# A change to a kernel

A Trainium2 kernel in Tile for eight cores. Each change is traced through the code before it is run; then its result is given, and at the end why.

## The inputs

From the reference program:

~~~python
kernel_name = 'mk_recurrent_d1_jaxref_r4_6bab86'
~~~

The reference program's inputs, by name, type and shape, before any split over the cores:

~~~text
L0_attn_x: bfloat16 [2, 2048, 256]
L0_attn_in_proj_w: bfloat16 [1024, 256]
L0_attn_conv_w: bfloat16 [512, 4]
L0_attn_conv_b: bfloat16 [512]
L0_attn_x_proj_w: bfloat16 [48, 512]
L0_attn_dt_proj_w: bfloat16 [512, 16]
L0_attn_dt_proj_b: bfloat16 [512]
L0_attn_A_log: bfloat16 [512, 16]
L0_attn_D: bfloat16 [512]
L0_attn_out_proj_w: bfloat16 [256, 512]
L0_attn_mlp_w1: bfloat16 [1024, 256]
L0_attn_mlp_w2: bfloat16 [256, 1024]
L0_ffn_gate_w: bfloat16 [256, 8]
L0_ffn_gate_b: bfloat16 [8]
L0_ffn_w1: bfloat16 [8, 256, 1024]
L0_ffn_b1: bfloat16 [8, 1024]
L0_ffn_w2: bfloat16 [8, 1024, 256]
L0_ffn_b2: bfloat16 [8, 256]
~~~

## The kernel

This version passes the check below. Parts that the changes do not touch are left out, as marked.

~~~python
import numpy as np
import ml_dtypes
import concourse.bass as bass
from concourse import mybir
BF = mybir.dt.bfloat16
F32 = mybir.dt.float32
ACT = mybir.ActivationFunctionType
ALU = mybir.AluOpType
NJ = 4
TB = 64
TC = 512
EPS_LN = 1e-5
EPS_RMS = 1.1920929e-07
# ... lines 14 to 16 left out
def _constants():
    ident = np.eye(128)
# ... lines 19 to 27 left out
        mask[d, m % 4, m // 4] = -1.0
        imask[d, d // 32] = 1.0
    ones = np.ones((128, 128))
    parts = [ident, ones, sel.reshape(128, -1), mask.reshape(128, -1), imask]
    return np.concatenate(parts, axis=1).astype(ml_dtypes.bfloat16)
def kernel(tc, ins, outs):
    nc = tc.nc
    out = outs[0]
    g = lambda n: ins["L0_" + n]
    x_d = g("attn_x")
    V, S, G, T = nc.vector, nc.scalar, nc.gpsimd, nc.tensor
    cst_np = _constants()
    cst_d = nc.inline_tensor(cst_np, name="cst_tab")
    hm_np = np.ones((8, 24, 1), np.float32)
    hm_np[0, 0:6] = 0.0
    hm_d = nc.inline_tensor(hm_np, name="halo_tab")
    from contextlib import ExitStack
    es = ExitStack()
    with es:
        W = es.enter_context(tc.sbuf_pool(name="w", bufs=1))
        K = es.enter_context(tc.sbuf_pool(name="keep", bufs=1))
        H = es.enter_context(tc.sbuf_pool(name="head", bufs=2))
        M = es.enter_context(tc.sbuf_pool(name="scan", bufs=2))
        P = es.enter_context(tc.psum_pool(name="mm", bufs=3))
        AE = es.enter_context(tc.psum_pool(name="pe", bufs=2))
        PY = es.enter_context(tc.psum_pool(name="py", bufs=1))
        es.enter_context(tc.manual_schedule())
        def mmps(shape, dt=F32):
            return P.tile(shape, dt, name="mm", tag="mm")
        S.preload_act_table_set("natural_log_exp_and_others")
        xt = K.tile([128, NJ, 256], BF, name="xt")
        xv = x_d.rearrange("b (j u) c -> b u j c", j=NJ)
        cw = W.tile([128, 4, 5], BF, name="cw")
        nc.sync.dma_start(out=cw[:, :, 0:4], in_=g("attn_conv_w").rearrange("(k p) c -> p k c", p=128))
        nc.sync.dma_start(out=cw[:, :, 4:5], in_=g("attn_conv_b").rearrange("(k p o) -> p k o", p=128, o=1))
        pid = nc.sync.partition_id()
        for b in range(2):
            nc.sync.dma_start(out=xt[b * TB:(b + 1) * TB, 0:1, :], in_=xv[b, bass.ds(pid * TB, TB), 0:1, :])
        xh0 = K.tile([6, 256], BF, name="xh0")
        xhr = K.tile([18, 256], BF, name="xhr")
        off0 = (pid * TB + (TC - 3)) % TC
        for b in range(2):
            nc.sync.dma_start(out=xh0[b * 3:b * 3 + 3, :], in_=x_d[b, bass.ds(off0, 3), :])
        cst = W.tile([128, 420], BF, name="cst")
        nc.scalar.dma_start(out=cst[:], in_=cst_d[:, :])
        ident = cst[:, 0:128]
        ones = cst[:, 128:256]
        sel = cst[:, 256:384].rearrange("p (j m) -> p j m", j=4)
        maskj = cst[:, 384:416]
        imask = cst[:, 416:420]
        stage = W.tile([128, 7168], BF, name="stage", tag="stage")
        win_n = stage[:, 0:2048].rearrange("p (a b) -> p a b", a=8)
        winv = g("attn_in_proj_w").rearrange("(k p) c -> p k c", p=128)
        nc.scalar.dma_start(out=win_n[:, 0:4, :], in_=winv[:, 0:4, :])
        hmask = K.tile([6, 1], F32, name="hmask")
        nc.sync.dma_start(out=hmask[:], in_=hm_d[bass.ds(pid, 1), 0:6, :].rearrange("a p o -> (a p) o"))
        xpw_n = W.tile([48, 512], BF, name="xpw_n")
        nc.scalar.dma_start(out=xpw_n[:], in_=g("attn_x_proj_w")[:, :])
        dtw_n = W.tile([128, 4, 16], BF, name="dtw_n")
        nc.gpsimd.dma_start(out=dtw_n[:], in_=g("attn_dt_proj_w").rearrange("(k p) c -> p k c", p=128))
        dtw = W.tile([17, 512], BF, name="dtw")
        nc.gpsimd.dma_start(out=dtw[16:17, :], in_=g("attn_dt_proj_b").rearrange("(o d) -> o d", o=1))
        alog = W.tile([128, 16], BF, name="alog")
        nc.gpsimd.dma_start(out=alog[:], in_=g("attn_A_log")[:, :])
        nc.sync.dma_start(out=win_n[:, 4:8, :], in_=winv[:, 4:8, :])
        for b in range(2):
            nc.sync.dma_start(out=xt[b * TB:(b + 1) * TB, 1:NJ, :], in_=xv[b, bass.ds(pid * TB, TB), 1:NJ, :])
        for j in range(1, NJ):
            for b in range(2):
                r0 = ((j - 1) * 2 + b) * 3
                nc.sync.dma_start(out=xhr[r0:r0 + 3, :], in_=x_d[b, bass.ds(pid * TB + (j * TC - 3), 3), :])
        gww = W.tile([128, 2, 8], BF, name="gww")
        nc.gpsimd.dma_start(out=gww[:], in_=g("ffn_gate_w").rearrange("(k p) e -> p k e", p=128))
        gb = W.tile([128, 8], BF, name="gb")
        nc.gpsimd.dma_start(out=gb[:], in_=g("ffn_gate_b").rearrange("(o e) -> o e", o=1).to_broadcast([128, 8]))
        Dv = W.tile([128, 4], BF, name="Dv")
        nc.gpsimd.dma_start(out=Dv[:].unsqueeze(2), in_=g("attn_D").rearrange("(k p o) -> p k o", p=128, o=1))
        b1n = W.tile([64, 128], BF, name="b1n")
        b2p = W.tile([128, 256], BF, name="b2p")
        V.memset(b2p[:], 0.0)
# ... lines 108 to 113 stand in the diff
            nc.sync.dma_start(out=w1[e][:], in_=g("ffn_w1")[e].rearrange("(k p) h -> p k h", p=128))
            nc.sync.dma_start(out=w2[e][:], in_=g("ffn_w2")[e].rearrange("(k p) d -> p k d", p=128))
# ... lines 116 to 146 stand in the diff
        def win_half(h):
            ps = mmps([128, 2, 512], BF)
            for k in range(2):
                for m in range(4):
                    T.transpose(ps[:, k, m * 128:(m + 1) * 128], win_n[:, 4 * h + m, k * 128:(k + 1) * 128], ident)
            S.copy(winT[:, 0, h * 512:(h + 1) * 512], ps[:, 0, :])
            (V.tensor_copy if h == 0 else S.copy)(winT[:, 1, h * 512:(h + 1) * 512], ps[:, 1, :])
        def diag_part(eng, m):
            eng.tensor_tensor(
                diag[:, 5 * m:5 * m + 5, :], ident.unsqueeze(1).to_broadcast([128, 5, 128]),
                cw[:, m, :].unsqueeze(2).to_broadcast([128, 5, 128]), ALU.mult)
        diag_part(G, 2)
# ... lines 159 to 172 stand in the diff
            T.transpose(ps[:, k, 0:128], xrn[:, k * 128:(k + 1) * 128], ident)
            T.transpose(ps[:, k, 128:134], xhn[0:6, k * 128:(k + 1) * 128], ident[0:6, 0:6])
        for k in range(2):
            S.copy(xr[:, 0, k, :, 0:3], ps[:, k, 128:134].rearrange("p (b u) -> p b u", b=2))
        V.tensor_copy(xr[:, 0, :, :, 3:], ps[:, :, 0:128].rearrange("p k (b u) -> p k b u", b=2))
        xpd = W.tile([128, 4, 16], BF, name="xpd")
        xpB = W.tile([128, 4, 128], BF, name="xpB")
        xpC = W.tile([128, 4, 128], BF, name="xpC")
        aex = W.tile([128, 16], F32, name="aex")
        acol = W.tile([128, 4, 4], F32, name="acol")
        b1c = W.tile([128, 64], F32, name="b1c")
        def prep1():
            ps = mmps([128, 4, 48], BF)
            for m in range(4):
                T.transpose(ps[:, m, :], xpw_n[:, m * 128:(m + 1) * 128], ident[0:48, 0:48])
            S.copy(xpd[:], ps[:, :, 0:16])
            for t, o in ((xpB, 16), (xpC, 32)):
                (S.copy if o == 16 else V.tensor_copy)(
                    t[:].rearrange("p m (c s) -> p m c s", c=8),
                    ps[:, :, o:o + 16].unsqueeze(2).to_broadcast([128, 4, 8, 16]))
            ps = mmps([16, 512], BF)
            for m in range(4):
                T.transpose(ps[:, m * 128:(m + 1) * 128], dtw_n[:, m, :], ident)
            S.copy(dtw[0:16, :], ps[:])
        def prep1b():
            S.activation(aex[:], alog[:], ACT.Exp)
            WA = H.tile([128, 4, 128], F32, name="WA", tag="e_h")
            V.tensor_tensor(
                WA[:].rearrange("p j (c s) -> p (j c) s", c=8),
                aex[:].unsqueeze(1).to_broadcast([128, 32, 16]),
                maskj.unsqueeze(2).to_broadcast([128, 32, 16]), ALU.mult)
            im = W.tile([128, 4], F32, name="im")
            V.tensor_copy(im[:], imask)
            ps = mmps([128, 4, 4])
            for jj in range(4):
                T.matmul(ps[:, jj, :], WA[:, jj, :], im[:], start=True, stop=True)
            V.tensor_copy(acol[:], ps[:])
        def sigm(pool, hps, n, tag):
            e = pool.tile([128, n], F32, name="e_" + tag)
            S.activation(e[:], hps, ACT.Exp, scale=-1.0)
# ... lines 213 to 297 stand in the diff
            for h in range(2):
                ps = mmps([128, 2, 2 * (TB + 3)])
                for mm in range(2):
                    m = 2 * h + mm
                    for k in range(2):
                        T.matmul(ps[:, mm, :], winT[:, k, m * 128:(m + 1) * 128],
                                 xr[:, j, k, :, :].rearrange("p b u -> p (b u)"), start=k == 0, stop=k == 1)
                (V.tensor_copy if first and h else S.copy)(
                    xp[:, 2 * h:2 * h + 2, :, :].rearrange("p m b u -> p m (b u)"), ps[:])
                if not first:
                    yield
            ps = mmps([128, 4, 128])
            for m in range(4):
                for k in range(4):
                    T.matmul(ps[:, m, :].rearrange("p (b u) -> p b u", b=2), diag[:, m * 5 + k, :], xp[:, m, :, k:k + TB], start=k == 0, stop=False)
                T.matmul(ps[:, m, :], diag[:, m * 5 + 4, :], ones, start=False, stop=True)
                if m == 1:
                    yield
            xc = H.tile([128, 4, 128], BF, name="xc")
            cps = ps[:].rearrange("p m t -> p (m t)")
            e = sigm(H, cps, 512, "h")
            if first:
                prep1()
            yield
            V.tensor_tensor(xc[:].rearrange("p m t -> p (m t)"), cps, e[:], ALU.mult)
            yield
            ps = mmps([128, 3, 128])
            for i, (wt, mo) in enumerate(((xpd, 16), (xpB, 128), (xpC, 128))):
                for m in range(4):
                    T.matmul(ps[0:mo, i, :], wt[:, m, :], xc[:, m, :], start=m == 0, stop=m == 3)
            dtl = H.tile([17, 128], BF, name="dtl")
            G.memset(dtl[:], 1.0)
            (V.tensor_copy if first else S.copy)(dtl[0:16, :], ps[0:16, 0, :])
            snd = H.tile([128, 2, 4, 4, TB], BF, name="snd", bufs=1)
            yield
            ps2 = mmps([128, 4, 128])
            for m in range(4):
                T.matmul(ps2[:, m, :], dtw[:, m * 128:(m + 1) * 128], dtl[:], start=True, stop=True)
            if first:
                prep1b()
            for b in range(2):
                S.copy(snd[:, b, :, 2:4, :],
                       ps[:, 1:3, b * TB:(b + 1) * TB].unsqueeze(1).to_broadcast([128, 4, 2, TB]))
            yield
            psf = ps2[:].rearrange("p m t -> p (m t)")
            av = H.tile([128, 512], F32, name="av", tag="e_h")
            S.activation(av[:], psf, ACT.Exp)
            (V if first else G).tensor_scalar(av[:], av[:], 1e15, None, ALU.min)
            yield
            S.activation(av[:], av[:], ACT.Ln, bias=1.0)
            yield
            V.tensor_tensor(snd[:, :, :, 0, :], ps2[:].rearrange("p q (b u) -> p b q u", b=2),
                            av[:].rearrange("p (q b u) -> p b q u", q=4, b=2), ALU.max)
            V.tensor_tensor(snd[:, :, :, 1, :], snd[:, :, :, 0, :], xc[:].rearrange("p q (b u) -> p b q u", b=2), ALU.mult)
            yield
            R[j] = M.tile([128, 8, 4, TB], BF, name="R", bufs=3)
# ... lines 354 to 372 stand in the diff
        du = [None] * NJ
        DR, AT, HT = {}, {}, {}
        yps = {}
        def load_du(j):
            du[j] = M.tile([128, 2, 512], BF, name="du")
            V.tensor_copy(du[j][:].rearrange("p k (r u) -> p k r u", r=8),
                          R[j][:, :, 0:2, :].rearrange("p r k u -> p k r u"))
        def load_dr(n):
            if n >= NQ:
                return
            j, jj = divmod(n, 4)
            if jj == 0:
                load_du(j)
            DR[n] = M.tile([128, 4, 2, 512], BF, name="DR", bufs=4)
            for i in range(4):
                r0 = 32 * i + jj
                nc.sync.dma_start(out=DR[n][:, i, :, :],
                                  in_=du[j][r0:r0 + 29:4, :, :].unsqueeze(1).to_broadcast([8, 16, 2, 512]))
        def bmul(n, eng):
            if n >= NQ:
                return
            j = n // 4
            v = DR[n][:, :, 1, :].rearrange("p i (r u) -> p i r u", r=8)
            eng.tensor_tensor(v, v, R[j][:, :, 2, :].unsqueeze(1).to_broadcast([128, 4, 8, TB]), ALU.mult)
        def expo(n, i):
            if n >= NQ:
                return
            at = M.tile([128, 512], F32, name="at", bufs=5)
            S.activation(at[:], DR[n][:, i, 0, :], ACT.Exp, scale=acol[:, n % 4, i:i + 1])
            AT[n, i] = at
        def scan1(n, i):
            j, jj = divmod(n, 4)
            if i == 0:
                HT[n] = M.tile([128, 4, 512], BF, name="ht", bufs=3)
            init = 0.0 if j == 0 else hprev[jj][:, i:i + 1]
            V.tensor_tensor_scan(HT[n][:, i, :], AT.pop((n, i))[:], DR[n][:, i, 1, :], init, ALU.mult, ALU.add)
        def vmul(n, eng):
            j, jj = divmod(n, 4)
            ht = HT[n]
            if j < NJ - 1:
                cy = M.tile([128, 4], F32, name=f"cy{jj}")
                V.tensor_copy(cy[:], ht[:, :, 511])
                hprev[jj] = cy
            v = ht[:].rearrange("p i (r u) -> p i r u", r=8)
            eng.tensor_tensor(v, v, R[j][:, :, 3, :].unsqueeze(1).to_broadcast([128, 4, 8, TB]), ALU.mult)
        def red(n):
            j, jj = divmod(n, 4)
            if jj == 0:
                yps[j] = PY.tile([128, 512], F32, name="yp")
            for i in range(4):
                T.matmul(yps[j][32 * i:32 * i + 32, :], sel[:, jj, :], HT[n][:, i, :], start=jj == 0, stop=jj == 3)
            if jj == 3:
                ys = M.tile([128, 8, TB], BF, name="ys")
                S.copy(ys[:].rearrange("p r u -> p (r u)"), yps[j][:])
                exchange(Y[j][:], ys[:], "R p S f -> S p R f", False, "b")
        woT = W.tile([128, 4, 256], BF, name="woT")
        m1T = W.tile([128, 2, 1024], BF, name="m1T")
        m2T = W.tile([128, 8, 256], BF, name="m2T")
        def load2():
            nc.sync.dma_start(out=wo_n, in_=g("attn_out_proj_w").rearrange("(k p) c -> p k c", p=128))
            nc.sync.dma_start(out=m1_n, in_=g("attn_mlp_w1").rearrange("(k p) c -> p k c", p=128))
            nc.sync.dma_start(out=m2_n, in_=g("attn_mlp_w2").rearrange("(k p) c -> p k c", p=128))
        def prep2():
            ps = mmps([128, 4, 256], BF)
# ... lines 437 to 443 stand in the diff
                for m in range(8):
                    T.transpose(ps[:, m * 128:(m + 1) * 128], m1_n[:, m, k * 128:(k + 1) * 128], ident)
                S.copy(m1T[:, k, :], ps[:])
                yield
            for h in range(2):
                ps = mmps([128, 4, 256], BF)
                for mm in range(4):
# ... lines 451 to 457 stand in the diff
            acc = PY.tile([128, NJ, 256], F32, name="acc")
            for tt in range(NJ):
                T.matmul(acc[:, tt, :], gwT[:, tt, :], b2p[:], start=tt % 2 == 0, stop=False, skip_group_check=True)
            pend, cur, mix = [], [None, None], []
            def second():
                hd, e, hb = pend.pop(0)
                if hb == 0:
                    for p in range(2):
                        cur[p] = AE.tile([128, 2, 256], F32, name="ae")
                for tt in range(NJ):
                    T.matmul(cur[tt // 2][:, tt % 2, :], hd[:, tt * 128:(tt + 1) * 128], w2[e][:, hb, :],
                             start=hb == 0 and tt % 2 == 0, stop=hb == 7, skip_group_check=True)
                if hb == 7:
                    dg = H.tile([128, NJ, 128], BF, name="dg")
                    G.tensor_tensor(dg[:], ident.unsqueeze(1).to_broadcast([128, NJ, 128]),
                                    gw[:, :, e:e + 1].to_broadcast([128, NJ, 128]), ALU.mult)
                    oe = H.tile([128, NJ, 256], BF, name="oe")
                    for p in range(2):
                        S.copy(oe[:, 2 * p:2 * p + 2, :], cur[p][:])
                    mix.append((dg, oe, e))
                    if e + 3 < 8:
                        load_expert(e + 3)
            def mixin():
                dg, oe, e = mix.pop(0)
                for tt in range(NJ):
                    T.matmul(acc[:, tt, :], dg[:, tt, :], oe[:, tt, :], start=False, stop=e == 7, skip_group_check=True)
            for e in range(8):
                for hb in range(8):
                    ps = mmps([128, 512])
                    for k in range(2):
                        T.matmul(ps[:], w1[e][:, k, hb * 128:(hb + 1) * 128],
                                 xnT[:, k, :, :].rearrange("p a t -> p (a t)"), start=k == 0, stop=k == 1)
                    hd = H.tile([128, 512], BF, name="hd", bufs=4)
                    S.activation(hd[:], ps[:], ACT.Relu, bias=b1c[:, e * 8 + hb:e * 8 + hb + 1])
                    pend.append((hd, e, hb))
                    if len(pend) > 2:
                        second()
                    if hb == 5 and mix:
                        mixin()
                    yield
            while pend:
                second()
# ... lines 500 to 516 stand in the diff
                T.matmul(ps[:], yg[:, m, :, :].rearrange("p b u -> p (b u)"), woT[:, m, :], start=m == 0, stop=m == 3)
            x1 = x1s[j]
            V.tensor_tensor(x1[:], ps[:], xn[:, j, :], ALU.add)
            yield
# ... lines 521 to 533 stand in the diff
            x1T = H.tile([128, 2, 128], BF, name="x1T")
            yield
            (V.tensor_copy if last else S.copy)(x1T[:], ps[:])
            hm = H.tile([128, 8, 128], BF, name="hm")
            pend = []
            for h in range(2):
                ps = mmps([128, 4, 128])
                for i in range(4):
                    m = h * 4 + i
# ... lines 543 to 551 stand in the diff
                T.matmul(ps[:], hm[:, m, :], m2T[:, m, :], start=m == 0, stop=m == 7)
            yield
            V.tensor_tensor(x1[:], x1[:], ps[:], ALU.add)
            yield
        def final(j0, n):
            ob = H.tile([128, n, 256], BF, name=f"ob{n}", bufs=1)
            for i in range(n):
                j = j0 + i
                x1 = x1s[j]
                E = V if n == 1 else G
                E.tensor_tensor(x1[:], x1[:], gs[:, j, :], ALU.mult)
                E.tensor_tensor(ob[:, i, :], x1[:], xt[:, j, :], ALU.add)
            og = W.tile([128, 8, n, 256], BF, name=f"og{n}", tag="stage" if n > 1 else "og1")
            exchange(og[:].rearrange("p r n c -> p r (n c)"), ob[:].rearrange("p n c -> p (n c)"), "R p f -> S p R f", True, "c")
            for i in range(n):
                j = j0 + i
                for b in range(2):
                    nc.sync.dma_start(
                        out=out[b, j * TC:(j + 1) * TC, :].rearrange("(r u) c -> u r c", r=8),
                        in_=og[b * TB:(b + 1) * TB, :, i, :])
        def run(gen):
# ... lines 573 to 619 stand in the diff
                if i == 2:
# ... lines 621 to 639 stand in the diff
        run(ca)
        final(0, 3)
        run(tail(3))
        final(3, 1)
~~~

## The check

Each version is built for the chip and then run in the instruction-level simulator with its race detector on. The run must end, and the outputs must be finite and agree with the reference within bounds. A version can fail by a data race, a semaphore race, a deadlock, NaN or inf, wrong values, a read of memory that it has not written, or a refusal by the build. The simulator fills memory that was never written with NaN and refuses most reads of bytes that still belong to an earlier tile. Tile gives a tile its slot at its first write; tiles of one tag take their slots in the order in which the code first writes them, while other ready work may be reordered; a deadlock over slots is found when the kernel is built.

## Change 1, to the kernel above

~~~diff
--- before.py
+++ after.py
@@ -108,6 +108,7 @@
         nc.sync.dma_start(out=b1n[:], in_=g("ffn_b1").rearrange("e (h p) -> (e h) p", p=128))
         nc.sync.dma_start(out=b2p[0:8, :], in_=g("ffn_b2")[:, :])
         w1, w2 = [None] * 8, [None] * 8
+        I32 = mybir.dt.int32
         def load_expert(e):
             w1[e] = W.tile([128, 2, 1024], BF, name="w1", bufs=3)
             w2[e] = W.tile([128, 8, 256], BF, name="w2", bufs=3)
@@ -116,31 +117,27 @@
         wo_n = stage[:, 2048:3072].rearrange("p (a b) -> p a b", a=2)
         m1_n = stage[:, 3072:5120].rearrange("p (a b) -> p a b", a=8)
         m2_n = stage[:, 5120:7168].rearrange("p (a b) -> p a b", a=2)
-        def stats(src, n, mv, i):
+        def stats(src, n, i):
             st = K.tile([n, 6], F32, name="st", bufs=2)
             V.bn_stats(st[0:n, :], src)
-            V.bn_aggr(mv[0:n, i, :], st[0:n, :])
-        def rstd(mv, rr):
-            V.tensor_scalar(rr[:, :, 0], mv[:, :, 1], EPS_LN, None, ALU.add)
-            V.tensor_scalar(rr[:, :, 1], mv[:, :, 1], 1.0 + EPS_RMS, EPS_RMS * EPS_LN, ALU.mult, ALU.add)
-            f = rr[:].rearrange("p a b -> p (a b)")
+            V.bn_aggr(mvA[0:n, i, :], st[0:n, :])
+        def rstd(lo, hi):
+            V.tensor_scalar(rrA[:, lo:hi, 0], mvA[:, lo:hi, 1], EPS_LN, None, ALU.add)
+            V.tensor_scalar(rrA[:, lo:hi, 1], mvA[:, lo:hi, 1], 1.0 + EPS_RMS, EPS_RMS * EPS_LN, ALU.mult, ALU.add)
+            f = rrA[:, lo:hi, :].rearrange("p a b -> p (a b)")
             S.activation(f, f, ACT.Ln)
             S.activation(f, f, ACT.Exp, scale=-0.5)
-        mv0 = K.tile([128, 2, 2], F32, name="mv0")
-        rr0 = K.tile([128, 2, 2], F32, name="rr0")
-        mvr = K.tile([128, 4, 2], F32, name="mvr")
-        rrr = K.tile([128, 4, 2], F32, name="rrr")
-        V.memset(mv0[:], 1.0)
-        V.memset(mvr[:], 1.0)
-        mean = [mv0[:, 0, 0:1]] + [mvr[:, i, 0:1] for i in range(3)]
-        rs1 = [rr0[:, 0, 0:1]] + [rrr[:, i, 0:1] for i in range(3)]
-        rs2 = [rr0[:, 0, 1:2]] + [rrr[:, i, 1:2] for i in range(3)]
+        mvA = K.tile([128, 6, 2], F32, name="mvA")
+        rrA = K.tile([128, 6, 2], F32, name="rrA")
+        V.memset(mvA[:], 1.0)
+        mean = [mvA[:, 1 + j, 0:1] for j in range(NJ)]
+        rs1 = [rrA[:, 1 + j, 0:1] for j in range(NJ)]
+        rs2 = [rrA[:, 1 + j, 1:2] for j in range(NJ)]
         xr = K.tile([128, NJ, 2, 2, TB + 3], BF, name="xr")
         xn = K.tile([128, NJ, 256], BF, name="xn")
-        lgr = K.tile([128, NJ, 8], F32, name="lgr")
+        lgr = K.tile([128, NJ + 1, 8], F32, name="lgr")
         xnT = K.tile([128, 2, NJ, 128], BF, name="xnT")
-        zs = K.tile([128, NJ, 4, 128], BF, name="zs")
-        xdz = K.tile([128, NJ, 4, 128], BF, name="xdz")
+        xd = K.tile([128, NJ, 4, 128], BF, name="xd")
         R = [None] * NJ
         winT = W.tile([128, 2, 1024], BF, name="winT")
         diag = W.tile([128, 20, 128], BF, name="diag")
@@ -159,14 +156,14 @@
         diag_part(G, 3)
         diag_part(V, 0)
         diag_part(V, 1)
-        stats(xt[:, 0, :], 128, mv0, 0)
-        stats(xh0[:], 6, mv0, 1)
-        rstd(mv0, rr0)
-        V.tensor_mul(rr0[0:6, 1, 1:2], rr0[0:6, 1, 1:2], hmask[:])
+        stats(xt[:, 0, :], 128, 1)
+        stats(xh0[:], 6, 0)
+        rstd(0, 2)
+        V.tensor_mul(rrA[0:6, 0, 1:2], rrA[0:6, 0, 1:2], hmask[:])
         xrn = H.tile([128, 256], BF, name="xrn")
         V.tensor_scalar(xrn[:], xt[:, 0, :], mean[0], rs2[0], ALU.subtract, ALU.mult)
         xhn = K.tile([18, 256], BF, name="xhn")
-        V.tensor_scalar(xhn[0:6, :], xh0[:], mv0[0:6, 1, 0:1], rr0[0:6, 1, 1:2], ALU.subtract, ALU.mult)
+        V.tensor_scalar(xhn[0:6, :], xh0[:], mvA[0:6, 0, 0:1], rrA[0:6, 0, 1:2], ALU.subtract, ALU.mult)
         win_half(0)
         ps = mmps([128, 2, 128 + 8], BF)
         for k in range(2):
@@ -213,85 +210,86 @@
             S.activation(e[:], e[:], ACT.Ln, bias=1.0)
             S.activation(e[:], e[:], ACT.Exp, scale=-1.0)
             return e
-        def silu(pool, o, hps, n, tag):
-            e = sigm(pool, hps, n, tag)
-            V.tensor_tensor(o, hps, e[:], ALU.mult)
+        def silu2(o, hps):
+            e = H.tile([128, 512], F32, name="e_t", tag="e_h")
+            S.activation(e[:], hps, ACT.Tanh, scale=0.5)
+            V.scalar_tensor_tensor(o, e[:], 1.0, hps, ALU.add, ALU.mult)
         def exchange(dst, src, pat, rep, stream):
             with tc.collective(replica_groups=GROUPS, shared_outs=[dst], sems=1, stream=stream) as cc:
                 (recv,) = cc.sems
                 kw = {"repeat": pat} if rep else {"rearrange": pat}
                 inc = cc.remote_dma_broadcast_einops(dst, src, remote_sem=recv, **kw)
                 cc.wait_inc(recv, inc, acquire=[dst])
+        xrn_t = {}
         def pre_stats():
             for i in range(3):
-                stats(xt[:, i + 1, :], 128, mvr, i)
-            stats(xhr[:], 18, mvr, 3)
-            rstd(mvr, rrr)
-            V.tensor_scalar(xhn[:], xhr[:], mvr[0:18, 3, 0:1], rrr[0:18, 3, 1:2], ALU.subtract, ALU.mult)
-            ps = mmps([128, 2, 32], BF)
-            for k in range(2):
-                T.transpose(ps[:, k, 0:18], xhn[:, k * 128:(k + 1) * 128], ident[0:18, 0:18])
-            for k in range(2):
-                S.copy(xr[:, 1:NJ, k, :, 0:3], ps[:, k, 0:18].rearrange("p (j b u) -> p j b u", j=3, b=2))
-        def pre(j):
+                stats(xt[:, i + 1, :], 128, i + 2)
+            stats(xhr[:], 18, 5)
+            rstd(2, 6)
+        def pre_norm(j):
+            V.tensor_scalar(xn[:, j, :], xt[:, j, :], mean[j], rs1[j], ALU.subtract, ALU.mult)
+            if j > 0:
+                xrn_t[j] = H.tile([128, 256], BF, name="xrn", bufs=3)
+                V.tensor_scalar(xrn_t[j][:], xt[:, j, :], mean[j], rs2[j], ALU.subtract, ALU.mult)
+            if j == 1:
+                V.tensor_scalar(xhn[:], xhr[:], mvA[0:18, 5, 0:1], rrA[0:18, 5, 1:2], ALU.subtract, ALU.mult)
+        xT_t = {}
+        def pre_tr(j):
             src = xt[:, j, :]
-            V.tensor_scalar(xn[:, j, :], src, mean[j], rs1[j], ALU.subtract, ALU.mult)
-            if j > 0:
-                xrn = H.tile([128, 256], BF, name="xrn")
-                V.tensor_scalar(xrn[:], src, mean[j], rs2[j], ALU.subtract, ALU.mult)
-            ps = mmps([128, 6, 128], BF)
+            ps = mmps([128, 7, 128], BF)
             for k in range(2):
                 if j > 0:
-                    T.transpose(ps[:, k, :], xrn[:, k * 128:(k + 1) * 128], ident)
+                    T.transpose(ps[:, k, :], xrn_t[j][:, k * 128:(k + 1) * 128], ident)
                 T.transpose(ps[:, 2 + k, :], xn[:, j, k * 128:(k + 1) * 128], ident)
                 T.transpose(ps[:, 4 + k, :], src[:, k * 128:(k + 1) * 128], ident)
+                if j == 1:
+                    T.transpose(ps[:, 6, k * 32:k * 32 + 18], xhn[:, k * 128:(k + 1) * 128], ident[0:18, 0:18])
+            if j == 1:
+                for k in range(2):
+                    V.tensor_copy(xr[:, 1:NJ, k, :, 0:3], ps[:, 6, k * 32:k * 32 + 18].rearrange("p (j b u) -> p j b u", j=3, b=2))
             if j > 0:
                 V.tensor_copy(xr[:, j, :, :, 3:], ps[:, 0:2, :].rearrange("p k (b u) -> p k b u", b=2))
             S.copy(xnT[:, :, j, :], ps[:, 2:4, :])
-            xT = H.tile([128, 2, 128], BF, name="xT")
-            S.copy(xT[:], ps[:, 4:6, :])
-            yield
-            ps = mmps([128, 8])
+            xT_t[j] = H.tile([128, 2, 128], BF, name="xT", bufs=4)
+            (V.tensor_copy if j % 2 else S.copy)(xT_t[j][:], ps[:, 4:6, :])
+        def pre_logit():
+            ps = mmps([128, NJ + 1, 8])
+            for j in range(NJ):
+                for k in range(2):
+                    T.matmul(ps[:, j, :], xT_t[j][:, k, :], gww[:, k, :], start=k == 0, stop=k == 1)
             for k in range(2):
-                T.matmul(ps[:], xT[:, k, :], gww[:, k, :], start=k == 0, stop=k == 1)
-            V.tensor_copy(lgr[:, j, :], ps[:])
-            yield
-        sw = W.tile([128, 8], F32, name="sw")
+                T.matmul(ps[:, NJ, :], ones, gww[:, k, :], start=k == 0, stop=k == 1)
+            V.tensor_copy(lgr[:], ps[:])
         gwT = W.tile([128, NJ, 128], BF, name="gwT")
         gw = K.tile([128, NJ, 8], BF, name="gw")
         def gating():
-            G.memset(gwT[:], 0.0)
-            ps = mmps([128, 64], BF)
-            T.transpose(ps[:], b1n[:], ident[0:64, 0:64])
-            S.copy(b1c[:], ps[:])
-            ps = mmps([128, 8])
-            for k in range(2):
-                T.matmul(ps[:], ones, gww[:, k, :], start=k == 0, stop=k == 1)
-            V.tensor_copy(sw[:], ps[:])
-            lg = K.tile([128, NJ, 8], F32, name="lg")
-            m8 = K.tile([128, NJ, 8], F32, name="m8")
+            sh = [128, NJ, 8]
+            lg = K.tile(sh, F32, name="lg")
+            m8 = K.tile(sh, F32, name="m8")
+            ex = K.tile(sh, F32, name="ex")
+            sm = K.tile([128, NJ], F32, name="sm")
+            V.tensor_tensor(lg[:], lgr[:, NJ:NJ + 1, :].to_broadcast(sh), mvA[:, 1:1 + NJ, 0:1].to_broadcast(sh), ALU.mult)
+            V.tensor_tensor(lg[:], lgr[:, 0:NJ, :], lg[:], ALU.subtract)
+            V.tensor_tensor(lg[:], lg[:], rrA[:, 1:1 + NJ, 0:1].to_broadcast(sh), ALU.mult)
+            V.tensor_tensor(lg[:], lg[:], gb[:].unsqueeze(1).to_broadcast(sh), ALU.add)
             for j in range(NJ):
-                V.tensor_scalar(lg[:, j, :], sw[:], mean[j], None, ALU.mult)
-                V.tensor_tensor(lg[:, j, :], lgr[:, j, :], lg[:, j, :], ALU.subtract)
-                V.scalar_tensor_tensor(lg[:, j, :], lg[:, j, :], rs1[j], gb[:], ALU.mult, ALU.add)
                 V.max(m8[:, j, :], lg[:, j, :])
-            yield
-            ex = K.tile([128, NJ, 8], F32, name="ex")
-            sm = K.tile([128, NJ], F32, name="sm")
-            V.tensor_tensor(ex[:], lg[:], m8[:, :, 0:1].to_broadcast([128, NJ, 8]), ALU.subtract)
+            V.tensor_tensor(ex[:], lg[:], m8[:, :, 0:1].to_broadcast(sh), ALU.subtract)
             S.activation(ex[:].rearrange("p a b -> p (a b)"), ex[:].rearrange("p a b -> p (a b)"), ACT.Exp)
-            yield
+            V.tensor_tensor(lg[:], lg[:], m8[:, :, 1:2].to_broadcast(sh), ALU.is_ge)
             V.tensor_reduce(sm[:], ex[:], mybir.AxisListType.X, ALU.add)
             V.reciprocal(sm[:], sm[:])
-            for j in range(NJ):
-                V.scalar_tensor_tensor(ex[:, j, :], lg[:, j, :], m8[:, j, 1:2], ex[:, j, :], ALU.is_ge, ALU.mult)
-                V.tensor_scalar(gw[:, j, :], ex[:, j, :], sm[:, j:j + 1], None, ALU.mult)
-            yield
+            V.tensor_tensor(ex[:], ex[:], lg[:], ALU.mult)
+            V.tensor_tensor(gw[:], ex[:], sm[:].unsqueeze(2).to_broadcast(sh), ALU.mult)
             ps = mmps([8, NJ, 128], BF)
             for j in range(NJ):
                 T.transpose(ps[:, j, :], gw[:, j, :], ident)
             S.copy(gwT[0:8, :, :], ps[:])
-            yield
+        def b1_prep():
+            G.memset(gwT[:], 0.0)
+            ps = mmps([128, 64], BF)
+            T.transpose(ps[:], b1n[:], ident[0:64, 0:64])
+            V.tensor_copy(b1c[:], ps[:])
         def head(j):
             first = j == 0
             xp = H.tile([128, 4, 2, TB + 3], BF, name="xp")
@@ -354,19 +352,17 @@
             exchange(R[j][:].rearrange("p r k u -> p r (k u)"), snd[:].rearrange("p b q k u -> p (b q) (k u)"),
                      "R p S f -> S p R f", False, "a")
             yield
+            G.tensor_tensor(xd[:, j, :, :], xc[:], Dv[:].unsqueeze(2).to_broadcast([128, 4, 128]), ALU.mult)
+            yield
+        zs = [None] * NJ
+        def zpart(j):
             ps = mmps([128, 4, 128])
             for m in range(4):
                 for k in range(2):
                     T.matmul(ps[:, m, :].rearrange("p (b u) -> p b u", b=2), winT[:, k, 512 + m * 128:512 + (m + 1) * 128],
                              xr[:, j, k, :, 3:], start=k == 0, stop=k == 1)
-            e = sigm(H, ps[:].rearrange("p m t -> p (m t)"), 512, "h")
-            yield
-            V.tensor_tensor(zs[:, j, :, :].rearrange("p m t -> p (m t)"), ps[:].rearrange("p m t -> p (m t)"), e[:], ALU.mult)
-            t = H.tile([128, 4, 128], BF, name="xd", tag="xd")
-            G.tensor_tensor(t[:], xc[:], Dv[:].unsqueeze(2).to_broadcast([128, 4, 128]), ALU.mult)
-            yield
-            G.tensor_tensor(xdz[:, j, :, :], t[:], zs[:, j, :, :], ALU.mult)
-            yield
+            zs[j] = H.tile([128, 4, 128], BF, name="zs")
+            silu2(zs[j][:].rearrange("p m t -> p (m t)"), ps[:].rearrange("p m t -> p (m t)"))
         hprev = [None] * 4
         Y = [K.tile([128, 8, TB], BF, name=f"Y{j}") for j in range(NJ)]
         NQ = 4 * NJ
@@ -437,7 +433,7 @@
             for m in range(4):
                 for k in range(2):
                     T.transpose(ps[:, m, k * 128:(k + 1) * 128], wo_n[:, k, m * 128:(m + 1) * 128], ident)
-            S.copy(woT[:], ps[:])
+            S.mul(woT[:], ps[:], 0.5)
             yield
             for k in range(2):
                 ps = mmps([128, 1024], BF)
@@ -451,7 +447,7 @@
                     m = h * 4 + mm
                     for k in range(2):
                         T.transpose(ps[:, mm, k * 128:(k + 1) * 128], m2_n[:, k, m * 128:(m + 1) * 128], ident)
-                S.copy(m2T[:, h * 4:(h + 1) * 4, :], ps[:])
+                S.mul(m2T[:, h * 4:(h + 1) * 4, :], ps[:], 0.5)
                 yield
         gs = K.tile([128, NJ, 256], BF, name="gs")
         def moe():
@@ -500,17 +496,23 @@
             mixin()
             yield
             for hh in range(2):
-                silu(H, gs[:, 2 * hh:2 * hh + 2, :].rearrange("p a t -> p (a t)"),
-                     acc[:, 2 * hh:2 * hh + 2, :].rearrange("p a t -> p (a t)"), 512, "h")
+                af = acc[:, 2 * hh:2 * hh + 2, :].rearrange("p a t -> p (a t)")
+                e = H.tile([128, 512], F32, name="e_t", tag="e_h")
+                S.activation(e[:], af, ACT.Tanh, scale=0.5)
+                V.tensor_scalar(e[:], e[:], 0.5, 0.5, ALU.mult, ALU.add)
+                V.tensor_tensor(gs[:, 2 * hh:2 * hh + 2, :].rearrange("p a t -> p (a t)"), af, e[:], ALU.mult)
                 yield
         x1s = [K.tile([128, 256], F32, name=f"x1_{j}") for j in range(NJ)]
         def tail(j):
             last = j == NJ - 1
             E1 = V if last else G
+            if zs[j] is None:
+                zpart(j)
+                yield
             yg = H.tile([128, 4, 2, TB], BF, name="yg")
             E1.tensor_tensor(yg[:], Y[j][:].rearrange("p (b q) u -> p q b u", b=2),
-                             zs[:, j, :, :].rearrange("p q (b u) -> p q b u", b=2), ALU.mult)
-            E1.tensor_tensor(yg[:].rearrange("p q b u -> p q (b u)"), yg[:].rearrange("p q b u -> p q (b u)"), xdz[:, j, :, :], ALU.add)
+                             xd[:, j, :, :].rearrange("p q (b u) -> p q b u", b=2), ALU.add)
+            E1.tensor_tensor(yg[:].rearrange("p q b u -> p q (b u)"), yg[:].rearrange("p q b u -> p q (b u)"), zs[j][:], ALU.mult)
             yield
             ps = mmps([128, 256])
             for m in range(4):
@@ -521,13 +523,23 @@
             sq = H.tile([128, 256], F32, name="sq", bufs=1)
             ss = H.tile([128, 1], F32, name="ss")
             S.activation(sq[:], x1[:], ACT.Square, accum_out=ss[:])
-            V.tensor_scalar(ss[:], ss[:], 1.0 / 256, EPS_RMS, ALU.mult, ALU.add)
-            yield
-            S.activation(ss[:], ss[:], ACT.Ln)
-            S.activation(ss[:], ss[:], ACT.Exp, scale=-0.5)
+            E2 = V if last else G
+            vh = H.tile([128, 1], F32, name="vh")
+            rt = H.tile([128, 1], F32, name="rt")
+            y0 = H.tile([128, 1], F32, name="y0")
+            E2.tensor_scalar(vh[:], ss[:], -0.5 / 256, -0.5 * EPS_RMS, ALU.mult, ALU.add)
+            E2.tensor_scalar(ss[:], ss[:], 1.0 / 256, EPS_RMS, ALU.mult, ALU.add)
+            E2.tensor_scalar(y0[:].bitcast(I32), ss[:].bitcast(I32), -0.5, 1597463007.0, ALU.mult, ALU.add)
+            for it in range(3):
+                if it == 1:
+                    yield
+                E2.tensor_tensor(rt[:], y0[:], y0[:], ALU.mult)
+                E2.tensor_tensor(rt[:], rt[:], vh[:], ALU.mult)
+                E2.tensor_scalar(rt[:], rt[:], 1.5, None, ALU.add)
+                E2.tensor_tensor(y0[:], y0[:], rt[:], ALU.mult)
             x1n = H.tile([128, 256], BF, name="x1n")
             yield
-            V.tensor_scalar(x1n[:], x1[:], ss[:], None, ALU.mult)
+            V.tensor_scalar(x1n[:], x1[:], y0[:], None, ALU.mult)
             ps = mmps([128, 2, 128], BF)
             for k in range(2):
                 T.transpose(ps[:, k, :], x1n[:, k * 128:(k + 1) * 128], ident)
@@ -543,9 +555,7 @@
                     for k in range(2):
                         T.matmul(ps[:, i, :], m1T[:, k, m * 128:(m + 1) * 128], x1T[:, k, :], start=k == 0, stop=k == 1)
                 pf = ps[:].rearrange("p m t -> p (m t)")
-                e = sigm(H, pf, 512, "h")
-                yield
-                V.tensor_tensor(hm[:, h * 4:(h + 1) * 4, :].rearrange("p m t -> p (m t)"), pf, e[:], ALU.mult)
+                silu2(hm[:, h * 4:(h + 1) * 4, :].rearrange("p m t -> p (m t)"), pf)
                 yield
             ps = mmps([128, 256])
             for m in range(8):
@@ -573,47 +583,63 @@
             for _ in gen:
                 pass
         hgen = head(0)
+        next(hgen)
+        load2()
+        for e in range(3):
+            load_expert(e)
+        pre_stats()
+        next(hgen)
+        for j in range(NJ):
+            pre_norm(j)
+        next(hgen)
+        pre_tr(1)
+        next(hgen)
+        pre_tr(0)
+        next(hgen)
+        pre_tr(2)
+        b1_prep()
         for _ in hgen:
             if R[0] is not None:
                 break
-        win_half(1)
-        pre_stats()
-        run(pre(1))
+        pre_tr(3)
+        pre_logit()
         h1 = head(1)
         next(h1)
+        gating()
+        mg = moe()
+        next(h1)
+        for _ in range(2):
+            next(mg)
         load_dr(0)
-        load_expert(0)
         load_dr(1)
-        next(h1)
-        run(pre(0))
-        run(pre(2))
-        next(h1)
-        run(pre(3))
+        load_dr(2)
+        for _ in range(3):
+            next(h1)
+            next(mg)
         for i in range(4):
             expo(0, i)
         bmul(0, V)
         bmul(1, G)
-        load_dr(2)
-        load_expert(1)
-        load2()
-        load_expert(2)
+        next(hgen)
+        next(mg)
+        def zall():
+            win_half(1)
+            yield
         def chain_a():
             yield from h1
             yield from head(2)
             yield from head(3)
+            S.preload_act_table_set("exp_and_others")
+            yield from zall()
             for j in range(NJ - 1):
                 while slot[0] < 16 * (j + 1) + 8:
                     yield
                 yield from tail(j)
-        mg = moe()
-        def chain_b():
-            yield from gating()
-            moe_on[0] = True
-            yield from hgen
-            yield from prep2()
-        slot, moe_on, credit = [0], [False], [0.0]
-        ca, cb = chain_a(), chain_b()
-        RATE = 1.2
+            zpart(NJ - 1)
+        slot, credit = [0], [0.0]
+        ca, cb = chain_a(), prep2()
+        RATE = 1.0
+        VPOOL = (3, 7, 11)
         for n in range(NQ):
             bmul(n + 2, G)
             for i in range(4):
@@ -621,19 +647,21 @@
                     load_dr(n + 3)
                 scan1(n, i)
                 expo(n + 1, i)
-                if moe_on[0]:
-                    credit[0] += RATE
+                credit[0] += RATE
                 while credit[0] >= 1:
                     credit[0] -= 1
                     next(mg, None)
                 next(ca, None)
                 if slot[0] < 8:
                     next(ca, None)
-                next(cb, None)
-                if i == 1 and n > 0:
+                else:
+                    next(cb, None)
+                if i == 1 and n > 0 and n - 1 not in VPOOL:
+                    red(n - 1)
+                if i == 3 and n > 0 and n - 1 in VPOOL:
                     red(n - 1)
                 slot[0] += 1
-            vmul(n, V)
+            vmul(n, G if n in VPOOL else V)
         slot[0] = 1000
         red(NQ - 1)
         run(mg)
~~~

### Trace

1. The hunks in order.
- `I32` is added. `stats`/`rstd` now use `mvA`/`rrA` [128,6,2], replacing four tiles. `lgr` gains a row; `zs`/`xdz` become `xd` plus rotating `zs`.
- Main-path stats use columns 1 (own rows) and 0 (halo).
- `silu2` (Tanh) replaces `silu`. `pre` splits into `pre_norm`, `pre_tr` and `pre_logit`; `gating` is batched; `b1_prep` is split off.
- `head` loses its z part; `zpart` is new. `woT` and `m2T` are scaled by 0.5.
- `moe` ends with Tanh. `tail` calls `zpart`, reorders `yg`, and takes rsqrt by a bit trick on G or V.
- The schedule is rewritten: `win_half(1)` moves late, a table preload is added, and `vmul` runs on G for n = 3, 7, 11 with a later `red`.

2. Who fills `mvA` and `rrA`? `V.memset(mvA[:], 1.0)` covers all six columns. `stats` writes 1 and 0 first, then `i + 2` = 2, 3, 4 and column 5. `mean[j]` is column 1+j, matching `xt[:, j]`. `rstd(0, 2)` and `rstd(2, 6)` fill all of `rrA` before `pre_norm`; rows 6 and up of column 0 hold 1.0, so Ln sees finite input. The mask hits `rrA[0:6, 0, 1:2]`, the halo's column. Closed.

3. Generator counts. `head(0)` yields after conv m==1 (Y1), sigm (Y2), xc (Y3), snd (Y4), the snd copies (Y5), Exp (Y6), Ln (Y7), max (Y8), the exchange (Y9) and xd (Y10). Five `next(hgen)` reach Y5; the for-loop breaks at Y9, when `R[0]` is set; the later `next(hgen)` runs the xd op to Y10. Nothing follows Y10, so leaving it there is harmless. `head(1)` has two extra yields, 12 in all, of which five are taken. No StopIteration arises.

4. Do the "mm" slots (3) cycle? Conv's `ps` lives to xc; `prep1` takes two more, released by its copies, so all three are used. `pre_tr(1)` follows xc. Then the [128,3,128] tile lives across Y4 with `pre_tr(0)`'s tile, whose readers are already written. `ps2` is the third, and `prep1b` takes the one `pre_tr(0)` frees. After Y5 only `ps2` stays live while `pre_tr(2)` and `b1_prep` each free theirs at once. In the main loop the head holds at most two and moe one, which moe's Relu frees. Each wait is met by an earlier-written reader. The widest new tile, [128,7,128] bf16, is 1792 B, inside one 2 KiB bank.

5. `xrn`: the first tile uses pool bufs 2, while `xrn_t` passes `bufs=3` under the same name. Does a slot run out? With three, `xrn_t[3]` takes the first xrn's slot, released by the early transposes. With two, `xrn_t[3]`'s V write waits for `pre_tr(1)`'s transposes of `xrn_t[1]`. Those come first for each k on PE, and need only `xrn_t[1]`, `xn[1]`, `xt` and a slot freed by `prep1`. The `xhn` transpose at k=0, however, precedes the k=1 xrn transpose, so `xhn` must be written: `pre_norm(1)` writes it before `pre_norm(3)` starts. No cycle in either reading. How the builder treats the mixed count is not printed.

6. `pre_tr(j)`: for j=0, `ps[:, 0:2]` is neither written nor read. For j=1, `ps[:, 6, k*32:k*32+18]` is written for k=0 and 1, and only those columns are copied. Runs of 18 bf16 at 64 B offsets are even and 4-byte aligned, the condition the Trainium skill's PSUM page sets for transposed elements to land at their own addresses. `xT` has four slots for four live tiles. `pre_logit` puts five sequential groups in one bank; each `start` clears bits but not the data of a finished group, by the same page.

7. Gating numbers: lg = (x·W − sum(W)·mean)·rs1 + gb, as before. `ex` is formed before `lg` becomes the `is_ge` mask, and `sm` is reduced before masking. `gwT`: `b1_prep` memsets it, then `gating` writes rows 0:8, then moe reads it. `b1c` is likewise written before moe's Relu. Same order of writers, right values.

8. `silu2` gives (tanh(x/2)+1)·x = 2·silu(x). `zs` feeds only `woT`, and `hm` feeds only `m2T`; both carry 0.5. The moe end uses 0.5·tanh+0.5, unscaled weight. `(Y+xd)*zs` equals the old Y·zs + xc·Dv·zs. One PSUM input per V instruction. Closed.

9. Tables: every Ln lies in `rstd` or `head`. `preload_act_table_set("exp_and_others")` follows `head(3)`; the ScalarE page lists exp, tanh and relu there. The first Tanh is in `zpart(0)`, later still.

10. Does `vmul(3, G)` meet the `R` rotation? `R` has three slots, so `R[3]` needs `R[0]`'s last reader, `vmul(3)`. Chain steps: h1 leaves 7, so Y9 is step 6; `head(2)` runs steps 8–19, `head(3)` 20–31 with its exchange at step 30. Slots 0–7 give two steps each, then slot s is step s+9, so step 30 is slot 21. `vmul(3)` is written after slot 15. Earlier on every queue, so no cycle. `R[1]` at step 6 is slot 2; `load_dr(4)` comes at slot 6.

11. `red(3)` comes at n=4, i=3 (slot 19), `red(4)` at n=5, i=1: the order on the single `yp` is kept. `HT[6]` (slot 24) needs `red(3)`; fine. Tails start at slots 24, 40 and 56; the Y exchanges are written at 19, 35 and 51. `red(15)` follows the loop. `vmul` on G touches only SBUF.

12. `zpart` needs `winT[..., 512:]`: `zall` runs at step 32 (slot 23), `zpart(0)` at slot 24. `stage` is next reused by `og3` in `final`, after `prep2` (five yields from slot 8) and `win_half(1)`. `zs` has two slots; `zpart(3)` comes after `tail(2)`.

13. The rsqrt: `vh` is taken from `ss` before `ss` is overwritten. For ss = 1, bits 1065353216·(−0.5) + 1597463007 ≈ 1064786400, which reads as about 0.966. The fp32 rounding (the VectorE page gives exactness only below 2^24) costs a few dozen units, removed by three steps y(1.5 + vh·y²). G sees SBUF only.

14. Space: the `zs`/`xdz`/`xd` changes give −4096 B, `xT` +1024, `xrn` +512, small tiles a few hundred; a net fall.

15. `xc` has two slots: `xc(0)` is last read at `next(hgen)`, before `head(2)`. `av` and `e_t` share `e_h`, but tails follow all heads in the chain.

16. The riskiest new access is `vmul(3, G)` against `R[3]`'s reuse of `R[0]`, closed by `vmul(n, G if n in VPOOL else V)` after slot 15 against slot 21. The mixed `xrn` count is the residual doubt. No printed line leads to a fault, so a pass is forecast.

Verdict before the run: it passes the check (chance of passing: 77 in 100).

### Result

The version was refused by the build.

~~~text
AssertionError: In a pool, same tags must have the same bufs, align_bytes and offset, but bufs 3 != 2 or align_bytes 32 != 32 or offset None != None for xrn
~~~

## Trying a fix

Step 5 found this fault, as a doubt it left open. The message's 2 is the default of pool `head` for the first `xrn` tile, and its 3 is `bufs=3` on `xrn_t[j]`; alignment 32 and offset None agree. The first tile has to declare 3 too.

~~~diff
--- before.py
+++ after.py
@@ -161,5 +161,5 @@
         rstd(0, 2)
         V.tensor_mul(rrA[0:6, 0, 1:2], rrA[0:6, 0, 1:2], hmask[:])
-        xrn = H.tile([128, 256], BF, name="xrn")
+        xrn = H.tile([128, 256], BF, name="xrn", bufs=3)
         V.tensor_scalar(xrn[:], xt[:, 0, :], mean[0], rs2[0], ALU.subtract, ALU.mult)
         xhn = K.tile([18, 256], BF, name="xhn")
~~~

Both `xrn` calls then declare 3, and no other printed tag mixes counts. `xrn_t[3]` takes the first tile's slot, whose transposes come before it, so no cycle arises. The third slot costs 512 B per partition, already counted in the change's net fall. What remains is a second fault that the build refusal hid, in the integer bit trick on the Pool engine or in the new schedule; the printed lines show none. Chance of passing: 77 in 100.

The patched version passed the check.

The run confirms that one count for both `xrn` calls lets the version build and pass the check; the patched version was not run on a chip. The patch cures the fault for the check and gives up no part of the change. Dropping `bufs=3` in `pre_norm` would also remove the mismatch: the counts would agree at 2, but `xrn_t[3]` would wait for the transposes of `xrn_t[1]`, which the code writes only later, in `pre_tr(1)`. That form was not run, so only step 5's reasoning speaks for it.

## Why change 1 failed

The message gives the rule: in one pool, tiles of one tag must have the same `bufs`, `align_bytes` and `offset`. Here both calls pass no `tag` and take their name as the tag, and the one without `bufs` takes the pool's count.

Before the change, `pre(j)` also made `H.tile([128, 256], BF, name="xrn")` without a count, so both calls agreed. The mismatch appears once the schedule reaches `pre_norm(1)`, since `pre_norm(0)` skips the `if j > 0` branch.

On a chip. The build refuses this version, so no program exists and nothing reaches a chip.

The trace in hindsight. Step 5 stood on the fault. It saw that "the first tile uses pool bufs 2, while `xrn_t` passes `bufs=3` under the same name", then tested only whether either slot count would deadlock. It closed with "How the builder treats the mixed count is not printed", and step 16 carried that as residual doubt. The trace weighed each count as if the builder would settle on one of the two. Step 16's "No printed line leads to a fault" is therefore false: the two calls that step 5 set side by side are printed, and together they are the fault.

The printed code pointed further: every other repeated tag there keeps one count, as `e_h` in `H` and `mm` in `P` do, and the old `pre(j)` passed no `bufs` for `xrn`. A tag whose slots are shared has one slot count, so two differing requests cannot both be met.

Step 5's reading with three slots is the one that the patched version builds, and it passed; the +512 in step 14 is the cost of that third slot.

To carry over. When a change adds or alters `bufs=`, `align_bytes` or `offset` on a tile call, or gives it a tag or name that the pool already uses, find every other call in that pool with the same tag, given or default, and compare these values, an omitted `bufs` standing for the pool's own. The build refuses a mismatch, so working out which count would be safe does not settle the case.
